# A change to a kernel

A Trainium2 kernel in raw Bass. Each change is traced through the code before it is run; then its result is given, and at the end why.

## The inputs

The reference program's inputs, by name, type and shape:

~~~text
L0_attn_x: float32 [1, 2048, 128]
L0_attn_Wq: float32 [128, 128]
L0_attn_Wk: float32 [128, 128]
L0_attn_Wv: float32 [128, 128]
L0_attn_Wo: float32 [128, 128]
L0_attn_Wf1: float32 [128, 8]
L0_attn_Wf2: float32 [8, 128]
L0_attn_Wg1: float32 [128, 8]
L0_attn_Wg2: float32 [8, 128]
L0_attn_norm_weight: float32 [128]
L0_ffn_gate_w: float32 [8, 128]
L0_ffn_we_gate: float32 [8, 128, 344]
L0_ffn_we_up: float32 [8, 128, 344]
L0_ffn_we_down: float32 [8, 344, 128]
L0_ffn_sw_gate: float32 [128, 344]
L0_ffn_sw_up: float32 [128, 344]
L0_ffn_sw_down: float32 [344, 128]
~~~

## The kernel

This version passes the check below. Parts that the changes do not touch are left out, as marked.

~~~python
from contextlib import ExitStack
import concourse.bass as bass
from concourse import mybir
P = 128
F32 = mybir.dt.float32
F32R = mybir.dt.float32r
I32 = mybir.dt.int32
ALU = mybir.AluOpType
ACT = mybir.ActivationFunctionType
AX_X = mybir.AxisListType.X
CHUNK = 512
TILES = CHUNK // P
EPS = 1e-5
RSQRT_MAGIC = 0x5F3759DF
NEWTON_STEPS = 3
def build(nc, x, Wq, Wk, Wv, Wo, Wf1, Wf2, Wg1, Wg2, norm_weight, gate_w,
          we_gate, we_up, we_down, sw_gate, sw_up, sw_down, out):
    _, TOKENS, E = x.shape
    D = Wf1.shape[1]
    HEADS = E // D
    NE, _, FD = we_gate.shape
    NX = NE + 1
    CHUNKS = TOKENS // CHUNK
    SCALE = float(D) ** -0.5
    ROWS = [(j, min(P, FD - j)) for j in range(0, FD, P)]
    NJ = len(ROWS)
# ... lines 27 to 32 stand in the diff
            return ctx.enter_context(nc.sbuf_tensor(name, shape, dt))
        def bank(name):
            return ctx.enter_context(nc.psum_tensor(name, [P, CHUNK], F32))
        def sem(name):
            return ctx.enter_context(nc.semaphore(name))
        w_out = sb("w_out", [P, E])
# ... lines 39 to 41 left out
        norm_w = sb("norm_w", [P, 1])
# ... lines 43 to 46 left out
        vrep_hi = sb("vrep_hi", [P, D, E], F32R)
        vrep_lo = sb("vrep_lo", [P, D, E], F32R)
# ... lines 49 to 52 left out
        down_hi = sb("down_hi", [P, NX, NJ, E], F32R)
        down_lo = sb("down_lo", [P, NX, NJ, E], F32R)
        ident = sb("ident", [P, P])
        head_of = sb("head_of", [P, HEADS])
# ... lines 57 to 71 stand in the diff
        k = sb("k", [P, CHUNK])
        f = sb("f", [P, CHUNK])
        g = sb("g", [P, CHUNK])
        state = sb("state", [P, 2, CHUNK])
# ... lines 76 to 78 left out
        qs_lo = sb("qs_lo", [P, 2, CHUNK], F32R)
        og = sb("og", [P, CHUNK])
        rs_rows = sb("rs_rows", [HEADS, CHUNK])
# ... lines 82 to 92 stand in the diff
        ff = sb("ff", [P, 2 * CHUNK])
        ff_hi = sb("ff_hi", [P, 2 * CHUNK], F32R)
        ff_lo = sb("ff_lo", [P, 2 * CHUNK], F32R)
        xs = sb("xs", [P, 2, CHUNK])
        xs_hi = sb("xs_hi", [P, 2, CHUNK], F32R)
        xs_lo = sb("xs_lo", [P, 2, CHUNK], F32R)
        sg = sb("sg", [P, 2, CHUNK])
        h = sb("h", [P, 2, CHUNK])
        h_hi = sb("h_hi", [P, 3, CHUNK], F32R)
        h_lo = sb("h_lo", [P, 3, CHUNK], F32R)
# ... lines 103 to 109 stand in the diff
        up_ps = [bank("up_ps0"), bank("up_ps1")]
        y_ps = bank("y_ps")
        w_ps = bank("w_ps")
        a_ps = bank("a_ps")
        o_ps = bank("o_ps")
        a_tok = a_ps[:].rearrange("p (i e) -> p i e", e=E)
        w_tok = w_ps[:].rearrange("p (i e) -> p i e", e=E)
        x_in_landed = [sem(f"x_in_landed{c}") for c in range(CHUNKS)]
        attn_w_landed = sem("attn_w_landed")
        small_w_landed = sem("small_w_landed")
        expert_landed = [sem(f"expert_landed{e}") for e in range(NX)]
        out_stored = sem("out_stored")
        pool_const = sem("pool_const")
# ... lines 123 to 129 stand in the diff
        attn_w_hi = sem("attn_w_hi")
        attn_w_ready = sem("attn_w_ready")
# ... lines 132 to 134 left out
        xn_made = sem("xn_made")
# ... lines 136 to 142 left out
        og_made = sem("og_made")
        sq_made = sem("sq_made")
        sq_summed = sem("sq_summed")
        rs_made = sem("rs_made")
        rs_turned = sem("rs_turned")
        rs_copied = sem("rs_copied")
        rs_spread = sem("rs_spread")
        on_made = sem("on_made")
        attn_projected = sem("attn_projected")
        attn_read = sem("attn_read")
        x2n_made = sem("x2n_made")
        x2_turned = sem("x2_turned")
        x2_copied = sem("x2_copied")
        x2_lo_made = sem("x2_lo_made")
        logits_made = sem("logits_made")
        z_made = sem("z_made")
        exp_made = sem("exp_made")
        cw_made = sem("cw_made")
        cw_turned = sem("cw_turned")
        cw_hi_made = sem("cw_hi_made")
        cw_lo_made = sem("cw_lo_made")
        v_spread = sem("v_spread")
        kv_made = sem("kv_made")
        scanned = sem("scanned")
# ... lines 167 to 170 left out
        qs_summed = sem("qs_summed")
        cw_spread = sem("cw_spread")
        xs_made = sem("xs_made")
        xs_hi_made = sem("xs_hi_made")
        xs_lo_made = sem("xs_lo_made")
        gate_done = sem("gate_done")
        up_done = sem("up_done")
        silu_done = sem("silu_done")
        h_made = sem("h_made")
        h_hi_made = sem("h_hi_made")
        h_lo_made = sem("h_lo_made")
        down_done = sem("down_done")
        y_copied = sem("y_copied")
# ... lines 184 to 190 stand in the diff
                eng.wait_ge(s, value)
        def cols(c):
            return bass.ds(c * CHUNK, CHUNK)
        def ff_cols(c):
            return bass.ds((c % 2) * CHUNK, CHUNK)
        def tile_of(buf, c, i):
            return buf[:, bass.ds(c * TILES + i, 1), :].squeeze(1)
        def tiles(c):
            return bass.ds(c * TILES, TILES)
        def three(out_ap, w_hi, w_lo, v_hi, v_lo, start=True, stop=True):
# ... lines 201 to 206 stand in the diff
            def load_expert(n):
                landed = expert_landed[n]
                gate, up, down = ((sw_gate, sw_up, sw_down) if n == 0
                                  else (we_gate[n - 1], we_up[n - 1], we_down[n - 1]))
                s = n % STAGE
                if n >= STAGE:
                    sp.wait_ge(expert_lo, n - STAGE + 1)
# ... lines 214 to 223 left out
            for i, w in enumerate((Wq, Wk, Wv)):
                sp.dma_start(raw_qkv[:, i, :], w).then_inc(attn_w_landed, 16)
            load_expert(0)
            for c in range(1, CHUNKS):
                sp.dma_start(x_res[:, c * TILES:(c + 1) * TILES, :],
                             x_tok[:, c * TILES:(c + 1) * TILES, :]).then_inc(x_in_landed[c], 16)
            for n in range(1, NX):
                load_expert(n)
# ... lines 232 to 238 stand in the diff
            nc.gpsimd.memset(ident[:], 0.0)
            nc.gpsimd.memset(head_of[:], 1.0)
            nc.gpsimd.memset(head_rows[:], 1.0)
# ... lines 242 to 257 left out
            nc.gpsimd.affine_select(out=pick_expert_f, in_=pick_expert_f, compare_op=ALU.not_equal,
                                    fill=1.0, base=-LO, pattern=[[-1, NE], [0, P]],
# ... lines 260 to 269 stand in the diff
                    pool.nop(nofuse=True)
                    nc.gpsimd.tensor_copy(carry[:, v:v + 1], state[:, v % 2, CHUNK - 1:CHUNK]).then_inc(carried, 1)
# ... lines 272 to 299 stand in the diff
            act.dma_start(raw_fg1[:, 1, :], Wg1).then_inc(small_w_landed, 16)
# ... lines 301 to 303 left out
            act.dma_start(norm_w[:], norm_weight.rearrange("(p a) -> p a", a=1)).then_inc(small_w_landed, 16)
# ... lines 305 to 311 stand in the diff
                    copy(xn_hi[:], a_ps[:]).then_inc(xn_hi_made, 1)
                if s == 2:
                    act.wait_ge(qk_projected, c + 1)
                    atleast(act, qs_made, D * c)
                    nc.scalar.activation(q[:], a_ps[:], ACT.Silu)
                    nc.scalar.activation(k[:], o_ps[:], ACT.Silu).then_inc(qk_made, 1)
                if s == 3:
                    act.wait_ge(fg_projected, c + 1)
                    atleast(act, og_made, c)
                    nc.scalar.activation(f[:], a_ps[:], ACT.Sigmoid)
                    nc.scalar.activation(g[:], o_ps[:], ACT.Sigmoid).then_inc(fg_made, 1)
                if 5 <= s < 5 + D:
                    v = s - 5
# ... lines 325 to 345 stand in the diff
                if s == 25:
# ... lines 347 to 410 stand in the diff
                    link(chain, c, nc.vector.tensor_tensor(t, t, mh, ALU.mult))
                    last = nc.vector.scalar_tensor_tensor(y, t, 1.5, y, ALU.add, ALU.mult)
# ... lines 413 to 444 stand in the diff
                                            ALU.subtract).then_inc(xn_lo_made, 1)
                if 4 <= s < 4 + D:
                    v = s - 4
                    if v == 0:
# ... lines 449 to 459 stand in the diff
                    nc.vector.tensor_tensor(qs[:, v % 2, :], state[:, v % 2, :], q[:], ALU.mult).then_inc(qs_made, 1)
                if s == 13:
# ... lines 462 to 526 stand in the diff
                atleast(dve, h_lo_made, STEPS * c + max(n - 1, 0))
                nc.vector.tensor_tensor(h[0:r, n % 2, :], sg[0:r, n % 2, :], up_ps[n % 2][0:r, :],
                                        ALU.mult).then_inc(h_made, 1)
# ... lines 530 to 549 stand in the diff
            vl = vrep_lo[:].rearrange("p v (h k) -> p v h k", k=D)
# ... lines 551 to 563 left out
            nc.vector.tensor_tensor(proj_lo[:, 2:4, :], fg, proj_hi[:, 2:4, :].bitcast(F32),
                                    ALU.subtract).then_inc(attn_w_ready, 1)
            nc.vector.memset(pick_v[:].bitcast(F32), 0.0).then_inc(pick_copied, 1)
            dve.wait_ge(pick_copied, 1)
            dve.wait_ge(consts_made, 1)
# ... lines 569 to 598 stand in the diff
                if s == 2:
                    pe.wait_ge(xn_lo_made, c + 1)
# ... lines 601 to 607 stand in the diff
                        pe.wait_ge(attn_w_ready, 2)
                    pe.wait_ge(qk_made, c + 1)
                    three(a_ps[:], proj_hi[:, 2, :], proj_lo[:, 2, :], xn_hi[:], xn_lo[:])
                    three(o_ps[:], proj_hi[:, 3, :], proj_lo[:, 3, :], xn_hi[:], xn_lo[:]).then_inc(fg_projected, 1)
                if 4 <= s < 4 + D:
# ... lines 613 to 667 stand in the diff
                e, j = divmod(n, NJ)
                pe.wait_ge(h_lo_made, STEPS * c + n + 1)
                if n == 0:
# ... lines 671 to 677 stand in the diff
                x_hi, x_lo = ff_hi[:, half], ff_lo[:, half]
# ... lines 679 to 692 stand in the diff
                      x_hi, x_lo).then_inc(gate_done, 1)
                if e >= 1:
                    pe.wait_ge(xs_lo_made, NE * c + e)
                    u_hi, u_lo = xs_hi[:, (e - 1) % 2, :], xs_lo[:, (e - 1) % 2, :]
                else:
                    u_hi, u_lo = x_hi, x_lo
                atleast(pe, h_made, STEPS * c + max(n - 1, 0))
                three(up_ps[n % 2][0:r, :], gu_hi[:, e, 1, row:row + r], gu_lo[:, e, 1, row:row + r],
# ... lines 701 to 714 stand in the diff
                turn(a_ps[0:D, i * E:(i + 1) * E], raw_fg1[:, i, :])
            turn(a_ps[:, 2 * E:2 * E + NE], raw_route[:], NE).then_inc(small_turned, 1)
            pe.wait_ge(small_copied, 1)
            for i in range(2):
# ... lines 719 to 734 stand in the diff
    import numpy as np
# ... lines 736 to 748 left out
~~~

## The check

Each version is built for the chip and then run in the instruction-level simulator with its race detector on. The run must end, and the outputs must be finite and agree with the reference within bounds. A version can fail by a data race, a semaphore race, a deadlock, NaN or inf, wrong values, a read of memory that it has not written, or a refusal by the build. The simulator fills memory that was never written with NaN and refuses most reads of bytes that still belong to an earlier tile.

## Change 1, to the kernel above

~~~diff
--- before.py
+++ after.py
@@ -27,6 +27,14 @@
     STEPS = NX * NJ
     LO = 32
     STAGE = 2
+    HEAD = 5
+    EARLY_AT = {0: [0, 1], 1: [2], 2: [3], 4: [4], 7: [5], 8: [6], 10: [7], 12: [8], 13: [9], 16: [10],
+                18: [11], 19: [12], 20: [13]}
+    LATE_AT = {1: [14], 2: [15], 3: [16], 5: [17], 6: [18], 8: [19], 9: [20], 11: [21], 12: [22], 15: [23],
+               17: [24], 19: [25]}
+    END_AT = {STEPS - HEAD + 1: [0], STEPS - HEAD + 2: [1], STEPS - HEAD + 3: [2], STEPS - HEAD + 4: [3]}
+    EARLY, LATE = range(0, 14), range(14, 26)
+    LATE_STEP = {stage: slot + HEAD for slot, stages in LATE_AT.items() for stage in stages}
     assert E == P and TOKENS % CHUNK == 0 and STEPS % 3 == 0 and NE % 2 == 0
     with ExitStack() as ctx:
         def sb(name, shape, dt=F32):
@@ -57,15 +65,17 @@
         head_rows = sb("head_rows", [HEADS, P])
         pick_v = sb("pick_v", [P, D, E], F32R)
         pick_expert = sb("pick_expert", [LO + NE, NE, P], F32R)
-        order = sb("order", [P, TILES, NE])
         x_res = sb("x_res", [P, TOKENS // P, E])
-        stats = sb("stats", [P, TILES, 6])
+        stats = sb("stats", [P, TOKENS // P, 6])
+        x_mom = sb("x_mom", [P, TOKENS // P, 2])
+        x_rs = sb("x_rs", [P, TOKENS // P])
         moments = sb("moments", [P, TILES, 2])
         var_eps = sb("var_eps", [P, TILES * HEADS])
         minus_half = sb("minus_half", [P, TILES * HEADS])
         rs = sb("rs", [P, TILES * HEADS])
         newton = sb("newton", [P, TILES * HEADS])
         xn = sb("xn", [P, TILES, E])
+        an = sb("an", [P, TILES, E])
         xn_hi = sb("xn_hi", [P, CHUNK], F32R)
         xn_lo = sb("xn_lo", [P, CHUNK], F32R)
         q = sb("q", [P, CHUNK])
@@ -82,11 +92,11 @@
         turns = sb("turns", [P, CHUNK])
         z = sb("z", [P, TILES, NE])
         ez = sb("ez", [P, TILES, NE])
-        prob = sb("prob", [P, TILES, NE])
-        rest = sb("rest", [P, TILES, NE])
+        prob = sb("prob", [P, TILES, 2 * NE])
+        rest = sb("rest", [P, TILES, 2 * NE])
+        best = sb("best", [P, TILES, 8])
+        keys = sb("keys", [P, TILES, 8])
         cand = sb("cand", [P, TILES, NE])
-        first = sb("first", [P, TILES, NE])
-        second = sb("second", [P, TILES, NE])
         cw = sb("cw", [P, TILES, NE])
         top = sb("top", [P, 8, TILES])
         cw_rows = sb("cw_rows", [LO + NE, 2 * CHUNK], F32R)
@@ -103,7 +113,6 @@
         y_t = sb("y_t", [P, CHUNK])
         y_stats = sb("y_stats", [P, TILES, 6])
         y_mom = sb("y_mom", [P, TILES, 2])
-        x_out = sb("x_out", [P, TILES, E])
         raw_qkv = y_t[:, 0:3 * E].rearrange("p (w e) -> p w e", w=3)
         pick_expert_f = xs[0:LO + NE].rearrange("p a b -> p (a b)").rearrange("p (e m) -> p e m", e=NE)
         gate_ps = [bank("gate_ps0"), bank("gate_ps1")]
@@ -123,7 +132,7 @@
         consts_made = sem("consts_made")
         stage_cleared = sem("stage_cleared")
         cw_cleared = sem("cw_cleared")
-        picks_made = sem("picks_made")
+        keys_made = sem("keys_made")
         small_turned = sem("small_turned")
         small_copied = sem("small_copied")
         fg_composed = sem("fg_composed")
@@ -184,7 +193,8 @@
         y_turned = sem("y_turned")
         y_read = sem("y_read")
         x_out_made = sem("x_out_made")
-        attn_chain = sem("attn_chain")
+        x_chain = sem("x_chain")
+        late_chain = sem("late_chain")
         y_chain = sem("y_chain")
         def atleast(eng, s, value):
             if not (isinstance(value, int) and value <= 0):
@@ -201,6 +211,48 @@
             nc.tensor.matmul(out_ap, w_hi, v_hi, start=start, stop=False)
             nc.tensor.matmul(out_ap, w_hi, v_lo, start=False, stop=False)
             return nc.tensor.matmul(out_ap, w_lo, v_hi, start=False, stop=stop)
+        def round_of(c, feed_forward, late, early, end):
+            for slot in range(STEPS):
+                n = slot + HEAD
+                if n < STEPS:
+                    feed_forward(n, c, late is not None)
+                else:
+                    feed_forward(n - STEPS, c + 1, late is not None)
+                for stage in EARLY_AT.get(slot, []) if early else []:
+                    early(stage, c + 2)
+                for stage in LATE_AT.get(slot, []) if late else []:
+                    late(stage, c + 1)
+                for stage in END_AT.get(slot, []):
+                    end(stage, c)
+        def program(eng, feed_forward, late, early, end, expert=None, late_counted=None):
+            split = 0
+            for stage in EARLY:
+                early(stage, 0)
+                if expert and stage in (1, 3, 11, 12):
+                    expert(split)
+                    split += 1
+            for stage in EARLY:
+                if stage + LATE[0] in LATE:
+                    late(stage + LATE[0], 0)
+                early(stage, 1)
+                if expert and stage % 2 == 1 and split < NX:
+                    expert(split)
+                    split += 1
+            if late_counted:
+                late_counted()
+            for n in range(HEAD):
+                feed_forward(n, 0, False)
+            with eng.Fori(0, CHUNKS - 2) as c:
+                round_of(c, feed_forward, late, early, end)
+            round_of(CHUNKS - 2, feed_forward, late, None, end)
+            for n in range(HEAD, STEPS):
+                feed_forward(n, CHUNKS - 1, False)
+            for n in range(2):
+                feed_forward(n, CHUNKS, False)
+            for stage in range(4):
+                end(stage, CHUNKS - 1)
+        def spread_bank(c, v):
+            return gate_ps[0] if isinstance(c, int) and c < 2 and v % 2 else a_ps
         block = ctx.enter_context(nc.Block())
         @block.sync
         def _(sp):
@@ -232,7 +284,7 @@
             out_tok = out[0].rearrange("(i p) e -> p i e", p=P)
             with sp.Fori(0, CHUNKS) as c:
                 sp.wait_ge(x_out_made, c + 1)
-                sp.dma_start(out_tok[:, tiles(c), :], x_out[:]).then_inc(out_stored, 16)
+                sp.dma_start(out_tok[:, tiles(c), :], x_res[:, tiles(c), :]).then_inc(out_stored, 16)
             sp.wait_ge(out_stored, 16 * CHUNKS)
         @block.gpsimd
         def _(pool):
@@ -260,10 +312,9 @@
                                     channel_multiplier=1).then_inc(consts_made, 1)
             nc.gpsimd.memset(raw_down[:], 0.0).then_inc(stage_cleared, 1)
             nc.gpsimd.memset(cw_rows[:].bitcast(F32), 0.0).then_inc(cw_cleared, 1)
-            for e in range(NE):
-                last = nc.gpsimd.memset(order[:, :, e:e + 1], float(NE - e))
-            last.then_inc(picks_made, 1)
-            def attention(s, c):
+            nc.gpsimd.memset(prob[:, :, NE:2 * NE], -1.0)
+            nc.gpsimd.memset(keys[:], -1.0).then_inc(keys_made, 1)
+            def early(s, c):
                 if 5 <= s < 5 + D:
                     v = s - 5
                     pool.wait_ge(scanned, D * c + v + 1)
@@ -272,28 +323,29 @@
                     pool.wait_ge(qs_hi_made, D * c + v + 1)
                     nc.gpsimd.tensor_tensor(qs_lo[:, v % 2, :], qs[:, v % 2, :], qs_hi[:, v % 2, :].bitcast(F32),
                                             ALU.subtract).then_inc(qs_lo_made, 1)
-            def split_low(n, c):
-                pool.wait_ge(h_hi_made, STEPS * c + n + 1)
-                nc.gpsimd.tensor_tensor(h_lo[:, n % 3, :], h[:, n % 2, :], h_hi[:, n % 3, :].bitcast(F32),
-                                        ALU.subtract).then_inc(h_lo_made, 1)
-            def expert_low(n):
+            def late(s, c):
+                pass
+            def end(s, c):
+                pass
+            def feed_forward(n, c, beside):
+                if n >= 1 or not (isinstance(c, int) and c == 0):
+                    before = (n - 1) % STEPS
+                    pool.wait_ge(h_hi_made, STEPS * c + n)
+                    nc.gpsimd.tensor_tensor(h_lo[:, before % 3, :], h[:, before % 2, :],
+                                            h_hi[:, before % 3, :].bitcast(F32),
+                                            ALU.subtract).then_inc(h_lo_made, 1)
+                e, j = divmod(n, NJ)
+                if j == 1 and e < NE and not (isinstance(c, int) and c == CHUNKS):
+                    pool.wait_ge(xs_hi_made, NE * c + e + 1)
+                    nc.gpsimd.tensor_tensor(xs_lo[:, e % 2, :], xs[:, e % 2, :], xs_hi[:, e % 2, :].bitcast(F32),
+                                            ALU.subtract).then_inc(xs_lo_made, 1)
+            def expert(n):
                 pool.wait_ge(expert_hi, n + 1)
                 s = n % STAGE
                 nc.gpsimd.tensor_tensor(gu_lo[:, n], raw_gu[:, s], gu_hi[:, n].bitcast(F32), ALU.subtract)
                 nc.gpsimd.tensor_tensor(down_lo[:, n], raw_down[:, s], down_hi[:, n].bitcast(F32),
                                         ALU.subtract).then_inc(expert_lo, 1)
-            for s in range(STEPS):
-                attention(s, 0)
-                if s % 2 == 0 and s // 2 < NX:
-                    expert_low(s // 2)
-            with pool.Fori(0, CHUNKS - 1) as c:
-                for n in range(STEPS):
-                    if n >= 1:
-                        split_low(n - 1, c)
-                    attention(n, c + 1)
-                split_low(STEPS - 1, c)
-            for n in range(STEPS):
-                split_low(n, CHUNKS - 1)
+            program(pool, feed_forward, late, early, end, expert)
         @block.scalar
         def _(act):
             act.dma_start(raw_fg1[:, 0, :], Wf1).then_inc(small_w_landed, 16)
@@ -305,7 +357,7 @@
             act.dma_start(w_out[:], Wo).then_inc(small_w_landed, 16)
             def copy(dst, src):
                 return nc.scalar.activation(dst, src, ACT.Copy)
-            def attention(s, c):
+            def early(s, c):
                 if s == 1:
                     act.wait_ge(xn_turned, c + 1)
                     atleast(act, v_spread, D * c)
@@ -325,21 +377,21 @@
                     act.wait_ge(qs_made, D * c + v + 1)
                     atleast(act, qs_summed, D * c + v - 1)
                     copy(qs_hi[:, v % 2, :], qs[:, v % 2, :]).then_inc(qs_hi_made, 1)
+            def late(s, c):
                 if s == 14:
                     act.wait_ge(og_made, c + 1)
-                    atleast(act, sq_summed, c)
+                    atleast(act, logits_made, c)
                     nc.scalar.activation(turns[:], og[:], ACT.Square).then_inc(sq_made, 1)
                 if s == 15:
                     act.wait_ge(rs_turned, c + 1)
                     atleast(act, rs_spread, c)
-                    copy(rs_rows[:], a_ps[0:HEADS, :]).then_inc(rs_copied, 1)
+                    copy(rs_rows[:], w_ps[0:HEADS, :]).then_inc(rs_copied, 1)
                 if s == 21:
                     act.wait_ge(x2_turned, c + 1)
-                    atleast(act, down_done, STEPS * (c - 1))
                     half = ff_cols(c)
-                    copy(turns[:], a_ps[:])
-                    copy(ff[:, half], a_ps[:])
-                    copy(ff_hi[:, half], a_ps[:]).then_inc(x2_copied, 1)
+                    copy(turns[:], w_ps[:])
+                    copy(ff[:, half], w_ps[:])
+                    copy(ff_hi[:, half], w_ps[:]).then_inc(x2_copied, 1)
                 if s == 23:
                     act.wait_ge(z_made, c + 1)
                     nc.scalar.activation(ez[:], z[:], ACT.Exp).then_inc(exp_made, 1)
@@ -347,64 +399,50 @@
                     act.wait_ge(cw_turned, c + 1)
                     if isinstance(c, int):
                         act.wait_ge(cw_cleared, 1)
-                    copy(cw_rows[0:NE, ff_cols(c)], a_ps[0:NE, :]).then_inc(cw_hi_made, 1)
-            def high(n, c):
-                act.wait_ge(h_made, STEPS * c + n + 1)
-                atleast(act, down_done, STEPS * c + max(n - 2, 0))
-                copy(h_hi[:, n % 3, :], h[:, n % 2, :]).then_inc(h_hi_made, 1)
-            def feed_forward(n, c):
-                act.wait_ge(gate_done, STEPS * c + n + 1)
-                atleast(act, h_made, STEPS * c + max(n - 1, 0))
-                r = ROWS[n % NJ][1]
-                nc.scalar.activation(sg[0:r, n % 2, :], gate_ps[n % 2][0:r, :], ACT.Silu).then_inc(silu_done, 1)
-                if n >= 1:
-                    high(n - 1, c)
+                    copy(cw_rows[0:NE, ff_cols(c)], w_ps[0:NE, :]).then_inc(cw_hi_made, 1)
+            def feed_forward(n, c, beside):
+                if not (isinstance(c, int) and c == CHUNKS):
+                    act.wait_ge(gate_done, STEPS * c + n + 1)
+                    atleast(act, h_made, STEPS * c + max(n - 1, 0))
+                    r = ROWS[n % NJ][1]
+                    nc.scalar.activation(sg[0:r, n % 2, :], gate_ps[n % 2][0:r, :], ACT.Silu).then_inc(silu_done, 1)
+                elif n == 1:
+                    return
+                if n >= 1 or not (isinstance(c, int) and c == 0):
+                    before = (n - 1) % STEPS
+                    act.wait_ge(h_made, STEPS * c + n)
+                    atleast(act, down_done, STEPS * c + n - 3)
+                    copy(h_hi[:, before % 3, :], h[:, before % 2, :]).then_inc(h_hi_made, 1)
                 e, j = divmod(n, NJ)
                 if j == 1 and e < NE:
                     act.wait_ge(xs_made, NE * c + e + 1)
-                    atleast(act, up_done, STEPS * c + max(NJ * (e - 1) + NJ, 0) if e >= 2 else STEPS * c)
+                    atleast(act, up_done, STEPS * c + (NJ * e if e >= 2 else 0))
                     copy(xs_hi[:, e % 2, :], xs[:, e % 2, :]).then_inc(xs_hi_made, 1)
-            def feed_forward_end(c):
-                high(STEPS - 1, c)
-                act.wait_ge(down_done, STEPS * (c + 1))
-                atleast(act, y_turned, c)
-                copy(y_t[:], y_ps[:]).then_inc(y_copied, 1)
-            def expert_high(n):
+            def end(s, c):
+                if s == 0:
+                    act.wait_ge(down_done, STEPS * (c + 1))
+                    copy(y_t[:], y_ps[:]).then_inc(y_copied, 1)
+            def expert(n):
                 act.wait_ge(expert_landed[n], 64)
                 if n == 0:
                     act.wait_ge(stage_cleared, 1)
                 s = n % STAGE
                 copy(gu_hi[:, n], raw_gu[:, s])
                 copy(down_hi[:, n], raw_down[:, s]).then_inc(expert_hi, 1)
-            for s in range(STEPS):
-                attention(s, 0)
-                if s % 2 == 0 and s // 2 < NX:
-                    expert_high(s // 2)
-            with act.Fori(0, CHUNKS - 1) as c:
-                for n in range(STEPS):
-                    feed_forward(n, c)
-                    attention(n, c + 1)
-                feed_forward_end(c)
-            for n in range(STEPS):
-                feed_forward(n, CHUNKS - 1)
-            feed_forward_end(CHUNKS - 1)
+            program(act, feed_forward, late, early, end, expert)
         @block.vector
         def _(dve):
-            Y_LINKS = 3 + 2 + 3 * NEWTON_STEPS
+            Y_LINKS = 3 + 1 + 3 * NEWTON_STEPS + 1
             per_chunk = {y_chain: Y_LINKS}
             done = {}
             def link(chain, c, ins):
                 done[chain] = done.get(chain, 0) + 1
                 ins.then_inc(chain, 1)
                 dve.wait_ge(chain, c * per_chunk.get(chain, 0) + done[chain])
-            def finish(chain):
-                per_chunk[chain] = done.pop(chain)
-            def rsqrt(chain, c, n):
-                v, y, t, mh = var_eps[:, 0:n], rs[:, 0:n], newton[:, 0:n], minus_half[:, 0:n]
+            def rsqrt(chain, c, out_ap, n):
+                v, y, t, mh = var_eps[:, 0:n], out_ap, newton[:, 0:n], minus_half[:, 0:n]
                 nc.vector.tensor_scalar(mh, v, -0.5, None, ALU.mult)
-                link(chain, c, nc.vector.tensor_scalar(t.bitcast(I32), v.bitcast(I32), 1, None,
-                                                       ALU.logical_shift_right))
-                link(chain, c, nc.vector.tensor_scalar(y.bitcast(I32), t.bitcast(I32), -1.0, float(RSQRT_MAGIC),
+                link(chain, c, nc.vector.tensor_scalar(y.bitcast(I32), v.bitcast(I32), -0.5, float(RSQRT_MAGIC),
                                                        ALU.mult, ALU.add))
                 for step in range(NEWTON_STEPS):
                     link(chain, c, nc.vector.tensor_tensor(t, y, y, ALU.mult))
@@ -413,32 +451,39 @@
                     if step < NEWTON_STEPS - 1:
                         link(chain, c, last)
                 return last
-            def tile_stats(chain, c, src, st, mom, read=None):
-                for i in range(TILES):
-                    last = nc.vector.bn_stats(st[:, i, :], src(i))
+            def tile_stats(chain, c, src, mom, count=TILES):
+                for i in range(count):
+                    last = nc.vector.bn_stats(stats[:, i, :], src(i))
                 link(chain, c, last)
                 dve.nop(nofuse=True)
+                for i in range(count):
+                    last = nc.vector.bn_aggr(mom[:, i, :], stats[:, i, :])
+                link(chain, c, last)
+                link(chain, c, nc.vector.tensor_scalar(var_eps[:, 0:count], mom[:, 0:count, 1], EPS, None,
+                                                       ALU.add))
+            def normalise(dst, src, mean, rstd):
                 for i in range(TILES):
-                    last = nc.vector.bn_aggr(mom[:, i, :], st[:, i, :])
-                link(chain, c, last)
-                link(chain, c, nc.vector.tensor_scalar(var_eps[:, 0:TILES], mom[:, :, 1], EPS, None, ALU.add))
-            def normalise(dst, src, mom):
-                for i in range(TILES):
-                    last = nc.vector.tensor_scalar(dst[:, i, :], src(i), mom[:, i, 0:1], rs[:, i:i + 1],
+                    last = nc.vector.tensor_scalar(dst[:, i, :], src(i), mean(i), rstd(i),
                                                    ALU.subtract, ALU.mult)
                 return last
+            def mean(i):
+                return moments[:, i, 0:1]
+            def rstd(i):
+                return rs[:, i:i + 1]
             def spread(ap):
                 return ap.unsqueeze(2).to_broadcast([P, TILES, NE])
-            def attention(s, c):
-                def lk(ins):
-                    link(attn_chain, c, ins)
+            def early(s, c):
                 if s == 0:
-                    if isinstance(c, int):
-                        dve.wait_ge(x_in_landed[c], 16)
-                    tile_stats(attn_chain, c, lambda i: tile_of(x_res, c, i), stats, moments)
-                    lk(rsqrt(attn_chain, c, TILES))
+                    if isinstance(c, int) and c < 2:
+                        at, count = (0, TILES) if c == 0 else (TILES, TOKENS // P - TILES)
+                        for landed in x_in_landed[0:1] if c == 0 else x_in_landed[1:]:
+                            dve.wait_ge(landed, 16)
+                        tile_stats(x_chain, 0, lambda i: x_res[:, at + i, :], x_mom[:, at:at + count, :], count)
+                        link(x_chain, 0, rsqrt(x_chain, 0, x_rs[:, at:at + count], count))
                     atleast(dve, xn_turned, c)
-                    normalise(xn, lambda i: tile_of(x_res, c, i), moments).then_inc(xn_made, 1)
+                    normalise(xn, lambda i: tile_of(x_res, c, i),
+                              lambda i: x_mom[:, bass.ds(c * TILES + i, 1), 0:1].squeeze(1),
+                              lambda i: x_rs[:, bass.ds(c * TILES + i, 1)]).then_inc(xn_made, 1)
                 if s == 1:
                     dve.wait_ge(xn_hi_made, c + 1)
                     nc.vector.tensor_tensor(xn_lo[:], a_ps[:], xn_hi[:].bitcast(F32),
@@ -449,11 +494,12 @@
                         dve.wait_ge(qk_made, c + 1)
                         dve.wait_ge(fg_made, c + 1)
                     dve.wait_ge(v_spread, D * c + v + 1)
-                    nc.vector.tensor_tensor(a_ps[:], a_ps[:], k[:], ALU.mult).then_inc(kv_made, 1)
+                    kv = spread_bank(c, v)
+                    nc.vector.tensor_tensor(kv[:], kv[:], k[:], ALU.mult).then_inc(kv_made, 1)
                     dve.wait_ge(kv_made, D * c + v + 1)
                     atleast(dve, carried, D * c + v - 1)
                     first_state = 0.0 if isinstance(c, int) and c == 0 else carry[:, v:v + 1]
-                    nc.vector.tensor_tensor_scan(state[:, v % 2, :], f[:], a_ps[:], first_state,
+                    nc.vector.tensor_tensor_scan(state[:, v % 2, :], f[:], kv[:], first_state,
                                                  ALU.mult, ALU.add).then_inc(scanned, 1)
                     dve.wait_ge(scanned, D * c + v + 1)
                     atleast(dve, qs_lo_made, D * c + v - 1)
@@ -462,65 +508,69 @@
                     dve.wait_ge(qs_summed, D * c + D)
                     nc.vector.scalar_tensor_tensor(og[:], o_ps[:], SCALE, g[:], ALU.mult,
                                                    ALU.mult).then_inc(og_made, 1)
+            def late(s, c):
+                def lk(ins):
+                    link(late_chain, c, ins)
                 if s == 14:
                     dve.wait_ge(sq_summed, c + 1)
-                    lk(nc.vector.tensor_scalar(var_eps[:], a_ps[:, 0:TILES * HEADS], 1.0 / D, EPS,
+                    done[late_chain] = 0
+                    lk(nc.vector.tensor_scalar(var_eps[:], w_ps[:, 0:TILES * HEADS], 1.0 / D, EPS,
                                                ALU.mult, ALU.add))
-                    rsqrt(attn_chain, c, TILES * HEADS).then_inc(rs_made, 1)
+                    rsqrt(late_chain, c, rs[:], TILES * HEADS).then_inc(rs_made, 1)
                 if s == 16:
                     dve.wait_ge(rs_spread, c + 1)
-                    nc.vector.scalar_tensor_tensor(turns[:], og[:], norm_w[:], o_ps[:], ALU.mult,
+                    nc.vector.scalar_tensor_tensor(turns[:], og[:], norm_w[:], w_ps[:], ALU.mult,
                                                    ALU.mult).then_inc(on_made, 1)
                 if s == 17:
                     dve.wait_ge(attn_projected, c + 1)
-                    tile_stats(attn_chain, c, lambda i: a_tok[:, i, :], stats, moments)
+                    tile_stats(late_chain, c, lambda i: w_tok[:, i, :], moments)
                 if s == 18:
-                    lk(rsqrt(attn_chain, c, TILES))
-                    lk(normalise(xn, lambda i: a_tok[:, i, :], moments))
-                    lk(nc.vector.tensor_tensor(x_res[:, tiles(c), :], xn[:], x_res[:, tiles(c), :],
+                    lk(rsqrt(late_chain, c, rs[:, 0:TILES], TILES))
+                    normalise(an, lambda i: w_tok[:, i, :], mean, rstd).then_inc(attn_read, 1)
+                    dve.wait_ge(attn_read, c + 1)
+                    lk(nc.vector.tensor_tensor(x_res[:, tiles(c), :], an[:], x_res[:, tiles(c), :],
                                                ALU.add))
                 if s == 19:
-                    tile_stats(attn_chain, c, lambda i: tile_of(x_res, c, i), stats, moments)
+                    tile_stats(late_chain, c, lambda i: tile_of(x_res, c, i), moments)
                 if s == 20:
-                    lk(rsqrt(attn_chain, c, TILES))
-                    normalise(xn, lambda i: tile_of(x_res, c, i), moments).then_inc(x2n_made, 1)
+                    lk(rsqrt(late_chain, c, rs[:, 0:TILES], TILES))
+                    normalise(an, lambda i: tile_of(x_res, c, i), mean, rstd).then_inc(x2n_made, 1)
                 if s == 21:
                     dve.wait_ge(x2_copied, c + 1)
                     half = ff_cols(c)
-                    nc.vector.tensor_tensor(ff_lo[:, half], a_ps[:],
-                                            ff_hi[:, half].bitcast(F32), ALU.subtract).then_inc(x2_lo_made, 1)
+                    nc.vector.tensor_tensor(ff_lo[:, half], w_ps[:], ff_hi[:, half].bitcast(F32),
+                                            ALU.subtract).then_inc(x2_lo_made, 1)
                 if s == 22:
                     dve.wait_ge(logits_made, c + 1)
-                    logits = o_ps[:, 0:TILES * NE].rearrange("p (i e) -> p i e", e=NE)
+                    logits = w_ps[:, 0:TILES * NE].rearrange("p (i e) -> p i e", e=NE)
                     lk(nc.vector.tensor_reduce(top[:, 0, :], logits, AX_X, ALU.max))
                     nc.vector.tensor_tensor(z[:], logits, spread(top[:, 0, :]), ALU.subtract).then_inc(z_made, 1)
                 if s == 23:
                     dve.wait_ge(exp_made, c + 1)
                     lk(nc.vector.tensor_reduce(top[:, 1, :], ez[:], AX_X, ALU.add))
                     lk(nc.vector.reciprocal(top[:, 2, :], top[:, 1, :]))
-                    lk(nc.vector.tensor_tensor(prob[:], ez[:], spread(top[:, 2, :]), ALU.mult))
-                    place(lk, prob, top[:, 3, :], top[:, 4, :], first)
-                    lk(nc.vector.scalar_tensor_tensor(rest[:], first[:], -2.0, prob[:], ALU.mult, ALU.add))
+                    lk(nc.vector.tensor_tensor(prob[:, :, 0:NE], ez[:], spread(top[:, 2, :]), ALU.mult))
+                    dve.nop(nofuse=True)
+                    for i in range(TILES):
+                        last = nc.vector.max(best[:, i, :], prob[:, i, 0:NE])
+                    lk(last)
+                    nc.vector.tensor_copy(keys[:, :, 0:2], best[:, :, 0:2])
+                    lk(nc.vector.tensor_tensor(top[:, 3, :], best[:, :, 0], best[:, :, 1], ALU.add))
                 if s == 24:
-                    place(lk, rest, top[:, 5, :], top[:, 6, :], second)
-                    lk(nc.vector.tensor_tensor(cand[:], first[:], second[:], ALU.add))
-                    lk(nc.vector.tensor_tensor(cand[:], cand[:], prob[:], ALU.mult))
-                    lk(nc.vector.tensor_reduce(top[:, 7, :], cand[:], AX_X, ALU.add))
-                    lk(nc.vector.tensor_scalar(top[:, 0, :], top[:, 7, :], 1e-20, None, ALU.add))
-                    lk(nc.vector.reciprocal(top[:, 1, :], top[:, 0, :]))
-                    nc.vector.tensor_tensor(cw[:], cand[:], spread(top[:, 1, :]), ALU.mult).then_inc(cw_made, 1)
+                    for i in range(TILES):
+                        nc.vector.match_replace(rest[:, i, :], keys[:, i, :], prob[:, i, :], 0.0)
+                    lk(nc.vector.tensor_scalar(top[:, 4, :], top[:, 3, :], 1e-20, None, ALU.add))
+                    nc.vector.tensor_tensor(cand[:], prob[:, :, 0:NE], rest[:, :, 0:NE], ALU.subtract)
+                    lk(nc.vector.reciprocal(top[:, 5, :], top[:, 4, :]))
+                    nc.vector.tensor_tensor(cw[:], cand[:], spread(top[:, 5, :]), ALU.mult).then_inc(cw_made, 1)
                 if s == 25:
                     dve.wait_ge(cw_hi_made, c + 1)
-                    nc.vector.tensor_tensor(cw_rows[LO:LO + NE, ff_cols(c)], a_ps[0:NE, :],
+                    nc.vector.tensor_tensor(cw_rows[LO:LO + NE, ff_cols(c)], w_ps[0:NE, :],
                                             cw_rows[0:NE, ff_cols(c)].bitcast(F32),
                                             ALU.subtract).then_inc(cw_lo_made, 1)
-            def place(lk, values, largest, rank, mask):
-                lk(nc.vector.tensor_reduce(largest, values[:], AX_X, ALU.max))
-                lk(nc.vector.tensor_tensor(cand[:], values[:], spread(largest), ALU.is_equal))
-                lk(nc.vector.tensor_tensor(cand[:], cand[:], order[:], ALU.mult))
-                lk(nc.vector.tensor_reduce(rank, cand[:], AX_X, ALU.max))
-                lk(nc.vector.tensor_tensor(mask[:], cand[:], spread(rank), ALU.is_equal))
-            def feed_forward(n, c):
+            def feed_forward(n, c, beside):
+                if isinstance(c, int) and c == CHUNKS:
+                    return
                 r = ROWS[n % NJ][1]
                 dve.wait_ge(silu_done, STEPS * c + n + 1)
                 dve.wait_ge(up_done, STEPS * c + n + 1)
@@ -530,20 +580,22 @@
                 e, j = divmod(n, NJ)
                 if j == 0 and e < NE:
                     dve.wait_ge(cw_spread, NE * c + e + 1)
+                    atleast(dve, xs_lo_made, NE * c + e - 1)
                     nc.vector.tensor_tensor(xs[:, e % 2, :], ff[:, ff_cols(c)], w_ps[:],
                                             ALU.mult).then_inc(xs_made, 1)
-                if j == 1 and e < NE:
-                    dve.wait_ge(xs_hi_made, NE * c + e + 1)
-                    nc.vector.tensor_tensor(xs_lo[:, e % 2, :], xs[:, e % 2, :], xs_hi[:, e % 2, :].bitcast(F32),
-                                            ALU.subtract).then_inc(xs_lo_made, 1)
-            def feed_forward_end(c):
-                dve.wait_ge(y_turned, c + 1)
-                tile_stats(y_chain, c, lambda i: w_tok[:, i, :], y_stats, y_mom)
-                link(y_chain, c, rsqrt(y_chain, c, TILES))
-                atleast(dve, out_stored, 16 * c)
-                normalise(x_out, lambda i: w_tok[:, i, :], y_mom).then_inc(y_read, 1)
-                dve.wait_ge(y_read, c + 1)
-                nc.vector.tensor_tensor(x_out[:], x_out[:], x_res[:, tiles(c), :], ALU.add).then_inc(x_out_made, 1)
+            def end(s, c):
+                if s == 1:
+                    dve.wait_ge(y_turned, c + 1)
+                    done[y_chain] = 0
+                    tile_stats(y_chain, c, lambda i: a_tok[:, i, :], moments)
+                if s == 2:
+                    link(y_chain, c, rsqrt(y_chain, c, rs[:, 0:TILES], TILES))
+                if s == 3:
+                    link(y_chain, c, normalise(an, lambda i: a_tok[:, i, :], mean, rstd))
+                    nc.vector.tensor_tensor(x_res[:, tiles(c), :], an[:], x_res[:, tiles(c), :],
+                                            ALU.add).then_inc(x_out_made, 1)
+            def late_counted():
+                per_chunk[late_chain] = done[late_chain]
             dve.wait_ge(attn_w_landed, 48)
             v_cols = raw_qkv[:, 2, :].rearrange("p (h v) -> p v h", v=D).unsqueeze(3).to_broadcast([P, D, HEADS, D])
             vh = vrep_hi[:].rearrange("p v (h k) -> p v h k", k=D)
@@ -569,30 +621,16 @@
             for v in range(D):
                 nc.vector.tensor_copy(pick_v[:, v, :].rearrange("p (h w) -> p h w", w=D)[:, :, v], head_of[:])
             nc.vector.tensor_copy(pick_expert[:], pick_expert_f).then_inc(pick_copied, 1)
-            dve.wait_ge(picks_made, 1)
-            for s in range(STEPS):
-                attention(s, 0)
-            finish(attn_chain)
-            for c in range(1, CHUNKS):
-                dve.wait_ge(x_in_landed[c], 16)
-            with dve.Fori(0, CHUNKS - 1) as c:
-                for n in range(STEPS):
-                    feed_forward(n, c)
-                    attention(n, c + 1)
-                feed_forward_end(c)
-                done.clear()
-            for n in range(STEPS):
-                feed_forward(n, CHUNKS - 1)
-            feed_forward_end(CHUNKS - 1)
-            assert done[y_chain] == Y_LINKS
+            dve.wait_ge(keys_made, 1)
+            program(dve, feed_forward, late, early, end, None, late_counted)
         @block.tensor
         def _(pe):
             def turn(dst, src, rows=P):
                 return nc.tensor.transpose(dst, src, ident[0:rows, 0:rows])
-            def attention(s, c):
+            def early(s, c):
                 if s == 1:
                     pe.wait_ge(xn_made, c + 1)
-                    atleast(pe, cw_lo_made, c)
+                    atleast(pe, scanned, D * c)
                     for i in range(TILES):
                         last = turn(a_tok[:, i, :], xn[:, i, :])
                     last.then_inc(xn_turned, 1)
@@ -601,7 +639,7 @@
                     if isinstance(c, int):
                         pe.wait_ge(attn_w_ready, 1)
                     three(a_ps[:], proj_hi[:, 0, :], proj_lo[:, 0, :], xn_hi[:], xn_lo[:])
-                    atleast(pe, z_made, c)
+                    atleast(pe, og_made, c)
                     three(o_ps[:], proj_hi[:, 1, :], proj_lo[:, 1, :], xn_hi[:], xn_lo[:]).then_inc(qk_projected, 1)
                 if s == 3:
                     if isinstance(c, int):
@@ -613,55 +651,63 @@
                     v = s - 4
                     if v == 0:
                         pe.wait_ge(fg_made, c + 1)
-                    atleast(pe, scanned, D * c + v)
-                    three(a_ps[:], vrep_hi[:, v, :], vrep_lo[:, v, :], xn_hi[:], xn_lo[:]).then_inc(v_spread, 1)
+                    ring = 2 if isinstance(c, int) and c < 2 else 1
+                    atleast(pe, scanned, D * c + max(v + 1 - ring, 0))
+                    three(spread_bank(c, v)[:], vrep_hi[:, v, :], vrep_lo[:, v, :], xn_hi[:],
+                          xn_lo[:]).then_inc(v_spread, 1)
                 if 6 <= s < 6 + D:
                     v = s - 6
                     if v == 0 and isinstance(c, int):
                         pe.wait_ge(pick_copied, 2)
                     pe.wait_ge(qs_lo_made, D * c + v + 1)
                     nc.tensor.matmul(o_ps[:], pick_v[:, v, :], qs_hi[:, v % 2, :], start=(v == 0), stop=False)
-                    last = nc.tensor.matmul(o_ps[:], pick_v[:, v, :], qs_lo[:, v % 2, :], start=False,
-                                            stop=(v == D - 1))
-                    last.then_inc(qs_summed, 1)
+                    nc.tensor.matmul(o_ps[:], pick_v[:, v, :], qs_lo[:, v % 2, :], start=False,
+                                     stop=(v == D - 1)).then_inc(qs_summed, 1)
+            def late(s, c):
+                def xs_read():
+                    if not (isinstance(c, int) and c == 0):
+                        pe.wait_ge(xs_made, NE * (c - 1) + min(LATE_STEP[s] // NJ + 1, NE))
                 if s == 14:
                     pe.wait_ge(sq_made, c + 1)
-                    pe.wait_ge(scanned, D * c + D)
-                    for i in range(TILES):
-                        last = nc.tensor.matmul(a_ps[:, i * HEADS:(i + 1) * HEADS], turns[:, i * P:(i + 1) * P],
+                    xs_read()
+                    for i in range(TILES):
+                        last = nc.tensor.matmul(w_ps[:, i * HEADS:(i + 1) * HEADS], turns[:, i * P:(i + 1) * P],
                                                 head_of[:], start=True, stop=True)
                     last.then_inc(sq_summed, 1)
                 if s == 15:
                     pe.wait_ge(rs_made, c + 1)
                     for i in range(TILES):
-                        last = turn(a_ps[0:HEADS, i * P:(i + 1) * P], rs[:, i * HEADS:(i + 1) * HEADS])
+                        last = turn(w_ps[0:HEADS, i * P:(i + 1) * P], rs[:, i * HEADS:(i + 1) * HEADS])
                     last.then_inc(rs_turned, 1)
                 if s == 16:
                     pe.wait_ge(rs_copied, c + 1)
-                    pe.wait_ge(og_made, c + 1)
-                    nc.tensor.matmul(o_ps[:], head_rows[:], rs_rows[:], start=True, stop=True).then_inc(rs_spread, 1)
+                    xs_read()
+                    nc.tensor.matmul(w_ps[:], head_rows[:], rs_rows[:], start=True, stop=True).then_inc(rs_spread, 1)
                 if s == 17:
                     pe.wait_ge(on_made, c + 1)
-                    for i in range(TILES):
-                        last = nc.tensor.matmul(a_tok[:, i, :], turns[:, i * P:(i + 1) * P], w_out[:],
+                    xs_read()
+                    for i in range(TILES):
+                        last = nc.tensor.matmul(w_tok[:, i, :], turns[:, i * P:(i + 1) * P], w_out[:],
                                                 start=True, stop=True)
                     last.then_inc(attn_projected, 1)
                 if s == 21:
                     pe.wait_ge(x2n_made, c + 1)
-                    for i in range(TILES):
-                        last = turn(a_tok[:, i, :], xn[:, i, :])
+                    xs_read()
+                    for i in range(TILES):
+                        last = turn(w_tok[:, i, :], an[:, i, :])
                     last.then_inc(x2_turned, 1)
                 if s == 22:
-                    pe.wait_ge(x2_copied, c + 1)
-                    for i in range(TILES):
-                        last = nc.tensor.matmul(o_ps[:, i * NE:(i + 1) * NE], turns[:, i * P:(i + 1) * P],
+                    pe.wait_ge(x2_lo_made, c + 1)
+                    xs_read()
+                    for i in range(TILES):
+                        last = nc.tensor.matmul(w_ps[:, i * NE:(i + 1) * NE], turns[:, i * P:(i + 1) * P],
                                                 route_t[:], start=True, stop=True)
                     last.then_inc(logits_made, 1)
                 if s == 25:
                     pe.wait_ge(cw_made, c + 1)
-                    pe.wait_ge(x2_lo_made, c + 1)
-                    for i in range(TILES):
-                        last = turn(a_ps[0:NE, i * P:(i + 1) * P], cw[:, i, :])
+                    xs_read()
+                    for i in range(TILES):
+                        last = turn(w_ps[0:NE, i * P:(i + 1) * P], cw[:, i, :])
                     last.then_inc(cw_turned, 1)
             def down(n, c):
                 r = ROWS[n % NJ][1]
@@ -671,7 +717,11 @@
                     atleast(pe, y_copied, c)
                 three(y_ps[:], down_hi[0:r, e, j, :], down_lo[0:r, e, j, :], h_hi[0:r, n % 3, :],
                       h_lo[0:r, n % 3, :], start=(n == 0), stop=(n == STEPS - 1)).then_inc(down_done, 1)
-            def feed_forward(n, c):
+            bank_left = {3: on_made, 4: attn_read, 6: z_made}
+            def feed_forward(n, c, beside):
+                if isinstance(c, int) and c == CHUNKS:
+                    down(STEPS - 2 + n, c - 1)
+                    return
                 e, j = divmod(n, NJ)
                 row, r = ROWS[j]
                 half = ff_cols(c)
@@ -679,14 +729,15 @@
                 if n == 0:
                     pe.wait_ge(x2_lo_made, c + 1)
                     pe.wait_ge(cw_lo_made, c + 1)
-                    atleast(pe, y_read, c)
-                if j == 0:
+                if j == 0 and isinstance(c, int) and c == 0 or n >= HEAD and j == 0:
                     pe.wait_ge(expert_lo, e + 1)
                 if j == 0 and e < NE:
                     if e >= 1:
                         pe.wait_ge(xs_made, NE * c + e)
+                    if beside and e in bank_left:
+                        pe.wait_ge(bank_left[e], c + 2)
                     pe.nop(nofuse=True)
-                    nc.tensor.matmul(w_ps[:], pick_expert[:, e, :], cw_rows[:, ff_cols(c)],
+                    nc.tensor.matmul(w_ps[:], pick_expert[:, e, :], cw_rows[:, half],
                                      start=True, stop=True).then_inc(cw_spread, 1)
                 atleast(pe, silu_done, STEPS * c + max(n - 1, 0))
                 three(gate_ps[n % 2][0:r, :], gu_hi[:, e, 0, row:row + r], gu_lo[:, e, 0, row:row + r],
@@ -701,14 +752,15 @@
                       u_hi, u_lo).then_inc(up_done, 1)
                 if n >= 2:
                     down(n - 2, c)
-            def feed_forward_end(c):
-                down(STEPS - 2, c)
-                down(STEPS - 1, c)
-                pe.wait_ge(y_copied, c + 1)
-                pe.wait_ge(xs_made, NE * (c + 1))
-                for i in range(TILES):
-                    last = turn(w_tok[:, i, :], y_t[:, i * P:(i + 1) * P])
-                last.then_inc(y_turned, 1)
+                elif not (isinstance(c, int) and c == 0):
+                    down(STEPS - 2 + n, c - 1)
+            def end(s, c):
+                if s == 1:
+                    pe.wait_ge(y_copied, c + 1)
+                    pe.wait_ge(scanned, D * min(c + 3, CHUNKS) if isinstance(c, int) else D * (c + 3))
+                    for i in range(TILES):
+                        last = turn(a_tok[:, i, :], y_t[:, i * P:(i + 1) * P])
+                    last.then_inc(y_turned, 1)
             pe.wait_ge(small_w_landed, 16 * 7)
             pe.wait_ge(consts_made, 1)
             for i in range(2):
@@ -719,16 +771,7 @@
                 last = nc.tensor.matmul(o_ps[:, i * E:(i + 1) * E], fg1_t[:, i, :], raw_fg2[:, i, :],
                                         start=True, stop=True)
             last.then_inc(fg_composed, 1)
-            for s in range(STEPS):
-                attention(s, 0)
-            with pe.Fori(0, CHUNKS - 1) as c:
-                for n in range(STEPS):
-                    feed_forward(n, c)
-                    attention(n, c + 1)
-                feed_forward_end(c)
-            for n in range(STEPS):
-                feed_forward(n, CHUNKS - 1)
-            feed_forward_end(CHUNKS - 1)
+            program(pe, feed_forward, late, early, end)
 _INS = ["x", "Wq", "Wk", "Wv", "Wo", "Wf1", "Wf2", "Wg1", "Wg2", "norm_weight"]
 _FFN = ["gate_w", "we_gate", "we_up", "we_down", "sw_gate", "sw_up", "sw_down"]
 def kernel(**inputs):
~~~

### Trace

1. The hunks, in the diff's order.
   - Constants: `HEAD`, `EARLY_AT`, `LATE_AT`, `END_AT`, `LATE_STEP`.
   - Buffers: `order`, `first`, `second` and `x_out` go; `x_mom`, `x_rs`, `an`, `best` and `keys` arrive; `stats`, `prob` and `rest` grow.
   - Semaphores: `picks_made` becomes `keys_made`; `attn_chain` becomes `x_chain` and `late_chain`.
   - `round_of`, `program`, `spread_bank`: one shared schedule for four engines.
   - Sync: stores from `x_res`.
   - GpSimd: memsets of `prob` and `keys`; `feed_forward` now makes `h_lo` and `xs_lo`.
   - ScalarE: `early`/`late`/`feed_forward`/`end`; late stages read `w_ps`.
   - VectorE: statistics of x made ahead, late stages on `w_ps`, routing by `max` and `match_replace`, end on `a_ps`.
   - TensorE: late stages write `w_ps`, the y turn writes `a_ps`, `down` crosses chunks.

2. Sizes. Old stage 25 ran under `range(STEPS)`, so STEPS >= 26. It is a multiple of 3, and `best` and `keys` hold 8 entries per tile. NE=8, NX=9, NJ=3, STEPS=27 fits. `END_AT` is then {23:[0], 24:[1], 25:[2], 26:[3]}. Slot 0 is step 5, slot 21 is step 26, and slots 22 to 26 are steps 0 to 4 of the next chunk.

3. Can a late stage overwrite `w_ps` before `xs` has read it? `LATE_STEP` gives stage 14 step 6, 16 step 8, 17 step 10, 21 step 16, 22 step 17, 25 step 24. `xs_read` waits for `NE * (c - 1) + min(LATE_STEP[s] // NJ + 1, NE)`: at step 6 that is 3, the product for e=2, whose spread was issued at step 6. At step 10 it is 4, at step 16 it is 6, at step 24 it is 8. Each names the latest spread, so this side closes.

4. The other side: may a spread overwrite a late result? Spreads come at steps 9 (e=3), 12 (e=4), 15, 18 (e=6) and 21. `bank_left = {3: on_made, 4: attn_read, 6: z_made}`, waited at `c + 2`, covers stages 14-16, 17-18 and 21-22; late runs as chunk c+1, so its count is c+2. Stage 25 is followed by step 0 of the next chunk, which waits `cw_lo_made, c + 1`. Every reader is covered.

5. `a_ps` between rounds. The y turn at slot 24 waits `scanned` at `D * (c + 3)`, the last scan of early chunk c+2, made by slot 20. The normalisation that reads it is followed by a `link` wait, and only then does VectorE reach `xn_made`, for which the next early turn waits. Ordered.

6. `y_ps` across chunks. `down(26, c-1)` is issued in step 1 of chunk c, slot 23. ScalarE's `end(0)` in slot 23 waits `down_done, STEPS * (c + 1)` and copies; `down(0, c)` in slot 24 waits `y_copied`. `y_t` is rewritten a round later, after `down_done`, whose matmuls follow the previous turn on the TensorE queue. The Trainium skill's TensorE page states that matmuls start and complete in program order.

7. Chain counts. `tile_stats` links 3 times. `rsqrt` links once for the seed, and three times per Newton step less the last, if the unprinted line of the step links once, giving 9. The outer link makes 10 and the normalisation 11, total 14. `Y_LINKS = 3 + 1 + 3 * NEWTON_STEPS + 1` is 14. Agreement, and `per_chunk[late_chain]` is set after the first late chunk, before any c >= 1 uses it.

8. New operands. `prob[:, :, NE:2 * NE]` and `keys` are filled with -1.0 before `keys_made`, for which VectorE waits. `max` writes 8 values per tile; the two largest go to `keys[:, :, 0:2]`; the link after the following add precedes `match_replace`. The six other keys find the -1.0 half. Each name has a writer before its first read.

9. Now the ends of the schedule. `program` closes with
   `for n in range(2): feed_forward(n, CHUNKS, False)`
   on all four engines. What does each do with c = CHUNKS, an int?
   - TensorE: `down(STEPS - 2 + n, c - 1)` and return: two downs.
   - VectorE: returns at once.
   - ScalarE: for n=0 skips the SiLU and copies `h_hi` of step 26, after `h_made` at 27·CHUNKS; for n=1, `elif n == 1: return`.
   - GpSimd: no early return. The test `if n >= 1 or not (...)` is true for n=0 and for n=1.

10. GpSimd's counts. At n=0, `pool.wait_ge(h_hi_made, STEPS * c + n)` asks for 27·CHUNKS. At n=1 it asks for 27·CHUNKS + 1. How many increments does ScalarE give? Chunk 0 gives steps 1 to 26, 26 increments. Each chunk 1 to CHUNKS-1 gives 27. The call (0, CHUNKS) gives 1. Sum: 26 + 27·(CHUNKS-1) + 1 = 27·CHUNKS. The call (1, CHUNKS) returns before its copy.

11. Could something else raise `h_hi_made`? The only `then_inc(h_hi_made, 1)` printed is in ScalarE's `feed_forward`, and that function and GpSimd's stand complete in the diff. Middle trip as a check: chunk 1, n=1 asks for 27+1=28; by then 26 (chunk 0), 1 (n=0) and 1 (n=1) make 28, matching. Only the last call exceeds the supply, by one. The second guard, `c == CHUNKS`, protects only the `xs_lo` branch. So GpSimd's last wait never passes.

12. Does the output still finish? `h_lo_made` reaches 27·CHUNKS at n=0, so both last downs run, y is turned and stored. Only GpSimd stays in its block, and the run has to end, so this is a hang.

13. Weighing. The bank, chain and operand checks closed without a fault. The extra wait does not depend on timing: it is met on every schedule, at the run's tail. The forecast is a hang on GpSimd at `h_hi_made` 27·CHUNKS + 1. A race met earlier is the remaining alternative, and none was found.

Verdict before the run: it deadlocks (chance of passing: 3 in 100).

### Result

The version deadlocked.

~~~text
DeadlockException: Deadlock detected!
simulate(): machine quiescent with 6 timeline(s) still parked — deadlock:
  The program has branches, so an instruction said to be still to come may never run.
  Core 0: PL is stuck at I-615 (TensorTensor, kernel.py:334): h_hi_made (Sem174) is 108 and must be >= 109. Everything found on this core that adds to it has run; ACT I-1486 (Activation, kernel.py:359) is the last in program order.
  Core 0: PE is stuck at I-4799 (EventSemaphore, just after kernel.py:629): barrier_Pool_Activation_PE_DVE_SP_release (Sem97) is 0 and must be >= 1. PL I-4806 (EventSemaphore) would add 4, but comes 4 instructions after I-615, where PL is stuck.
  Core 0: ACT is stuck at I-4797 (EventSemaphore, just after kernel.py:359): barrier_Pool_Activation_PE_DVE_SP_release (Sem97) is 0 and must be >= 1. PL I-4806 (EventSemaphore) would add 4, but comes 4 instructions after I-615, where PL is stuck.
  Core 0: SP is stuck at I-4803 (EventSemaphore): barrier_Pool_Activation_PE_DVE_SP_release (Sem97) is 0 and must be >= 1. PL I-4806 (EventSemaphore) would add 4, but comes 4 instructions after I-615, where PL is stuck.
  Core 0: DVE is stuck at I-4801 (EventSemaphore, just after kernel.py:595): barrier_Pool_Activation_PE_DVE_SP_release (Sem97) is 0 and must be >= 1. PL I-4806 (EventSemaphore) would add 4, but comes 4 instructions after I-615, where PL is stuck.
~~~

## Trying a fix

Steps 9 to 11 found this fault. PL's `h_hi_made` at 108, wanted at 109, is step 10's sum with CHUNKS = 4. The `Sem97` waits of PE, ACT, SP and DVE follow from PL's. A repair must give GpSimd ScalarE's return at `n == 1`, since step 26 is already split at n = 0.

~~~diff
--- before.py
+++ after.py
@@ -329,4 +329,6 @@
                 pass
             def feed_forward(n, c, beside):
+                if n == 1 and isinstance(c, int) and c == CHUNKS:
+                    return
                 if n >= 1 or not (isinstance(c, int) and c == 0):
                     before = (n - 1) % STEPS
~~~

GpSimd's last wait becomes `h_hi_made` at 108, which ScalarE supplies, and `h_lo_made` still reaches the 108 that the last `down` needs. The dropped call had no other work, because the `xs_lo` branch is already guarded. The other engines had come to the closing barrier with no race reported. What remains is wrong values, which the deadlock would have hidden, in the new routing or the new rsqrt seed. That risk looks small. Chance of passing: 90 in 100.

The patched version passed the check.

The run confirms that the schedule ends once GpSimd returns at n = 1, and that the values, which the deadlock had kept from comparison, are within bounds; the patched version was not run on a chip. The patch cures the fault. It removes a surplus wait with its subtraction and gives up no overlap and no part of the change. The printed code shows no second place with the same slip.

## Why change 1 failed

A wait for at least a count passes only if the program's increments add up to that count; this follows from the code and the message. Before the change GpSimd called `split_low` once for each `high` on ScalarE, so the counts were equal.

A chip would be harmed too: the Trainium skill's page on debugging hangs lists unsatisfiable semaphore waits as a cause of hangs. Not run there.

The trace in hindsight. The trace's forecast of a deadlock was right, and steps 9 to 11 decided it. Step 7 has a false premise: it calls a line of the Newton step unprinted, but the kernel listing prints `link(chain, c, nc.vector.tensor_tensor(t, t, mh, ALU.mult))`, which links once, so the total of 14 holds without the "if". Step 2 need not guess NE, NX and NJ: the input `L0_ffn_we_gate` [8, 128, 344] gives NE=8, NX=9 and NJ=3, and the reported 108 agrees with 27 steps and four chunks. Step 12 is borne out: SP stands at the end barrier, past its wait on `out_stored`, so the stores had finished. The patched version passed, so no second fault was hidden behind the hang in this check.

To carry over. When several engines share one schedule with extra drain calls past the last chunk, compare each engine's guards in those calls and count increments against waits to the very last trip.
